# A change to a kernel

A Trainium2 kernel in Tile. Each change is traced through the code before it is run; then its result is given, and at the end why.

## The inputs

From the reference program:

~~~python
kernel_name = 'mk_adj_resnorm_d2_adj_1024_1dfe27'
def setup_inputs(seed: int = 0):
    np.random.seed(seed)
    _w = jnp.asarray
    def _rec_inputs():
        import jax
        import jax.numpy as jnp
        _gk = jax.random.key(seed)
        x = 7.22e-05 + 1 * jax.random.normal(jax.random.fold_in(_gk, 1), (2708, 1024), jnp.float32)
        _a = jax.random.bernoulli(jax.random.fold_in(_gk, 2), 0.00295421, (2708, 2708))
        _a = jnp.logical_or(_a, jnp.swapaxes(_a, -1, -2))
        _a = jnp.logical_or(_a, jnp.eye(2708, dtype=bool))
        adj = _a.astype(jnp.int32)
        return x, adj
    x, adj = _rec_inputs()
    def _L0_gnn_setup():
        import jax, jax.numpy as jnp
        import numpy as np
        N, D, O = (8192, 1024, 1024)
        key = jax.random.key(seed)
        ks = jax.random.split(key, 6)
        s = 1.0 / np.sqrt(D)
        x = jax.random.normal(ks[0], (N, D), dtype=jnp.float32)
        adj = jax.random.randint(ks[1], (N, N), 0, 2, dtype=jnp.int32)
        Wf = jax.random.normal(ks[2], (D, D), dtype=jnp.float32) * s
        Wg = jax.random.normal(ks[3], (D, D), dtype=jnp.float32) * s
        W = jax.random.normal(ks[4], (D, O), dtype=jnp.float32) * s
        bf = jnp.zeros((D,), dtype=jnp.float32)
        bg = jnp.zeros((D,), dtype=jnp.float32)
        bW = jnp.zeros((O,), dtype=jnp.float32)
        return {'x': x, 'adj': adj, 'Wf': Wf, 'bf': bf, 'Wg': Wg, 'bg': bg, 'W': W, 'bW': bW}
    _L0_gnn_all = _L0_gnn_setup()
    _L0_gnn_in = {k: v for k, v in _L0_gnn_all.items() if k in ('Wf', 'bf', 'Wg', 'bg', 'W', 'bW', )}
    del _L0_gnn_all
    def _L1_gnn_setup():
        import jax, jax.numpy as jnp
        import numpy as np
        N = 8192
        F_IN = 1024
        F_OUT = 1024
        ALPHA = 0.2
        NEG_INF = -9000000000000000.0
        key = jax.random.key(seed)
        k0, k1, k2, k3, k4 = jax.random.split(key, 5)
        input = jax.random.normal(k0, (N, F_IN), dtype=jnp.float32)
        W = jax.random.normal(k1, (F_IN, F_OUT), dtype=jnp.float32) * np.sqrt(2.0 / (F_IN + F_OUT)).astype(np.float32)
        a1 = jax.random.normal(k2, (F_OUT, 1), dtype=jnp.float32) * 0.05
        a2 = jax.random.normal(k3, (F_OUT, 1), dtype=jnp.float32) * 0.05
        adj = jax.random.randint(k4, (N, N), 0, 2, dtype=jnp.int32)
        return {'input': input, 'adj': adj, 'W': W, 'a1': a1, 'a2': a2}
    _L1_gnn_all = _L1_gnn_setup()
    _L1_gnn_in = {k: v for k, v in _L1_gnn_all.items() if k in ('W', 'a1', 'a2', )}
    del _L1_gnn_all
    return {
        "x": x,
        "adj": adj,
        "L0_gnn_Wf": _L0_gnn_in["Wf"],
        "L0_gnn_bf": _L0_gnn_in["bf"],
        "L0_gnn_Wg": _L0_gnn_in["Wg"],
        "L0_gnn_bg": _L0_gnn_in["bg"],
        "L0_gnn_W": _L0_gnn_in["W"],
        "L0_gnn_bW": _L0_gnn_in["bW"],
        "L1_gnn_W": _L1_gnn_in["W"],
        "L1_gnn_a1": _L1_gnn_in["a1"],
        "L1_gnn_a2": _L1_gnn_in["a2"],
    }
~~~

## The kernel

This version passes the check below. Parts that the changes do not touch are left out, as marked.

~~~python
from contextlib import ExitStack
import concourse.bass as bass
import concourse.tile as tile
from concourse import mybir
from concourse.masks import make_identity
from concourse._compat import with_exitstack
F32 = mybir.dt.float32
BF16 = mybir.dt.bfloat16
I32 = mybir.dt.int32
AF = mybir.ActivationFunctionType
ALU = mybir.AluOpType
AX = mybir.AxisListType
# ... lines 13 to 21 left out
        last = n - 128 * (nb - 1 - k) - 112 * k
# ... lines 23 to 25 left out
CAP = 40
NONE = 8192
# ... lines 28 to 45 left out
        self.tc, self.engine, self.last = tc, engine, None
# ... lines 47 to 80 left out
def listed_path(ctx, tc, x, adj, Wf, bf, Wg, bg, W, bW, W1, a1, a2, out):
    nc = tc.nc
    P = 128
    N, D = x.shape
    KC = D // P
    H = D // 512
    TW = D + 4
    NB = (N + P - 1) // P
    nsize = [min(P, N - P * b) for b in range(NB)]
    NG = (N + 31) // 32
    nrows = [32] + [P] * (NB - 1)
    valid = [N - 32 * (NG - 1)] + [P] * (NB - 1)
    start = [0] + [valid[0] + P * b for b in range(NB - 1)]
    groups = [[0]] + [list(range(g, g + 4)) for g in range(1, NG, 4)]
    QT = CAP // 4
    Q = 4
    assert len(TILES) == NG == 4 * NB - 3 and max(TILES) <= QT
    R0, R1 = 20, 33
    covers = lambda r: next(g for g in range(1, NG + 1, 4) if sum(TILES[:g]) >= r)
    NSL0 = covers(R1)
    pe, dve, act, pool, sp = (InOrder(tc, e) for e in (nc.tensor, nc.vector, nc.scalar, nc.gpsimd, nc.sync))
    const = ctx.enter_context(tc.tile_pool(name="const", bufs=1))
    small = ctx.enter_context(tc.tile_pool(name="small", bufs=3))
    dram = ctx.enter_context(tc.tile_pool(name="dram", bufs=1, space=bass.MemoryType.DRAM))
    ps_t = ctx.enter_context(tc.tile_pool(name="ps_t", bufs=2, space=bass.MemoryType.PSUM))
    ps_m = ctx.enter_context(tc.tile_pool(name="ps_m", bufs=2, space=bass.MemoryType.PSUM))
    ps_s = ctx.enter_context(tc.tile_pool(name="ps_s", bufs=1, space=bass.MemoryType.PSUM))
    LD = dram.tile([N * Q, QT], I32, name="LD")
# ... lines 109 to 148 stand in the diff
            in_offset=bass.IndirectOffsetOnAxis(ap=idx, axis=0), bounds_check=rows - 1, oob_is_err=False)
    wm = ctx.enter_context(tc.tile_pool(name="wm", bufs=1))
    M = wm.tile([P, KC, D], F32, name="M")
# ... lines 152 to 197 stand in the diff
            at = 0
            for n, a, b in BLOCKS:
                for k, (g0, g1) in ((0, a), (2, b)):
                    if g1 == g0 + 1:
                        nc.gpsimd.iota(h[:, at:at + n, k:k + 2], pattern=[[2, n], [1, 2]], base=g0,
                                       channel_multiplier=0, allow_small_or_imprecise_dtypes=True)
                    else:
# ... lines 205 to 212 stand in the diff
                    nc.gpsimd.tensor_copy(t, rest)
                    nc.gpsimd.dma_start(dst[i:i + 1], t)
                    if i < 2:
# ... lines 216 to 222 stand in the diff
                order += [(Wf, k)] + ([(Wg, k)] if k >= 4 else [])
            order += [(W1, k) for k in range(KC)]
            loaded = []
            def load_weights(upto):
                while len(loaded) < min(upto, len(order)):
                    w, k = order[len(loaded)]
                    t = stage.tile([P, D], F32, name="rows")
                    act.dma_start(t, w[k * P:(k + 1) * P, :])
                    loaded.append(t)
            at = iter(range(len(order)))
            def turned(dst):
                n = next(at)
                load_weights(n + 3)
                t = loaded[n]
                for k0 in range(0, KC, 4):
                    pt = ps_t.tile([P, 4, P], F32, name="pt")
# ... lines 239 to 352 stand in the diff
                    if r + 1 < CAP // 8:
                        nc.vector.match_replace(flat[:n], top, flat[:n], 0.0)
                j2 = cands.tile([P, CAP], F32, name="j2")
                nc.vector.tensor_scalar(j2[:n], L[:n, b, :], 0.0, 0.0, op0=ALU.is_gt, op1=ALU.add,
                                        accum_out=cnt[:n, b:b + 1])
# ... lines 358 to 440 stand in the diff
            pt = ps_t.tile([P, 4, P], F32, name="pt")
            at = slice(64, 64 + n) if halves and k0 and n < P else slice(0, n)
            for k in range(4):
                pe.transpose(pt[:, k, :n], rows[at, (k0 + k) * P:(k0 + k + 1) * P], ident[at, at])
            pts.append(pt)
        yield
        for k0, pt in zip(range(0, KC, 4), pts):
            if halves and k0 and n == P:
                for a, b in ((0, 64), (64, 0)):
                    act.copy(dst[:, k0:k0 + 4, a:a + 64], pt[:, :, b:b + 64])
            else:
                act.copy(dst[:, k0:k0 + 4, :n], pt[:, :, :n])
    def product(n, xT, w, row=None):
        pm = ps_m.tile([P, H, 512], F32, name="pm")
# ... lines 455 to 461 left out
    def half_product(pm, h, n, xT, w, row=None):
# ... lines 463 to 466 left out
    def two_products(n, xT, w, row=None):
        halves = [ps_m.tile([P, H, 512], F32, name="pm") for h in range(H)]
# ... lines 469 to 474 left out
    def split_product(xT, w, parts, row=None, pm=None):
        pm = ps_m.tile([P, H, 512], F32, name="pm") if pm is None else pm
        for h in range(H):
            c = slice(h * 512, (h + 1) * 512)
            if row is not None:
                pe.matmul(pm[:32, h, :], pick[:, row:row + 1].to_broadcast([P, 32]), rows3[:, c], start=True, stop=False)
            for k in range(KC // Q):
                for p in range(Q):
                    i = p * KC // Q + k
                    pe.matmul(pm[32 * p:32 * p + 32, h, :], xT[:, i, :32], w[:, i, c],
                              start=(k == 0 and (row is None or p > 0)), stop=(k + 1 == KC // Q))
        yield
        act.copy(parts, flat(pm))
        yield
        pm = ps_m.tile([P, H, 512], F32, name="pm")
        for h in range(H):
            pe.matmul(pm[:, h, :], rep, parts[:, h * 512:(h + 1) * 512], start=True, stop=True)
        return pm
# ... lines 493 to 498 left out
    flat = lambda pm: pm.rearrange("p h d -> p (h d)")
# ... lines 500 to 516 left out
        for _ in range(3):
# ... lines 518 to 529 left out
        units, at = [], 0
# ... lines 531 to 542 left out
    class Layer:
# ... lines 544 to 592 left out
        def sums(self, u, po, y):
            place = lambda k, h: 32 * ((k + 2 * h) % 4)
            def totals():
                pt = ps_t.tile([P, 4, P], F32, name="pt")
# ... lines 597 to 631 left out
            for h in range(H):
                rows = slice(0, P) if u.G == 4 else slice(place(0, h), place(0, h) + 32)
                c = slice(h * 512, (h + 1) * 512)
                act.activation(y[rows, c], po[rows, h, :], AF.Copy, scale=ri[rows, h:h + 1])
    def masked(u, ks=None):
# ... lines 637 to 641 left out
    class Halves(Layer):
        def soft(self, u, ks):
            k0, n = ks[0], len(ks)
            sc, shape = u.sc[:, k0:k0 + n, :], [P, n, u.T]
# ... lines 646 to 676 left out
        def sums(self, u, po, ks):
# ... lines 678 to 696 left out
        def out(self, u, po, ks, y):
            for rows in self.spans(ks):
                act.activation(y[rows], po[rows], AF.Copy, scale=u.ri[ks[0]][rows])
        def turn(self, y, ks, dst):
            pts = []
            for rows in self.spans(ks):
                pts.append(ps_t.tile([P, 4, P], F32, name="pt"))
                for c in range(4):
                    pe.transpose(pts[-1][:, c, rows], y[rows, c * P:(c + 1) * P], ident[rows, rows])
            yield
            n = 32 * len(ks)
            for h in range(H):
                act.copy(dst[:, 4 * h:4 * h + 4, 32 * ks[0]:32 * ks[0] + n], pts[h % len(pts)][:, :, 64 * h:64 * h + n])
    def load_lists(b):
        for g in groups[b]:
            gather(pool, SL[:, g, :], LD[:, :], idq[:, g:g + 1], N * Q)
    def spread(v, n, name):
        qd = small.tile([P, Q], F32, name=name)
# ... lines 715 to 723 stand in the diff
        seq = [1, 0, *range(2, NB)]
        units = cut(R0, 2, seq)
        lay = Layer(units, [ring], D, x, stp)
        xb, q, qd, F, Fr, xTs, yTs, Wp, y, Z = ({} for _ in range(10))
        def load_x(b):
            xb[b] = xp.tile([P, D], F32, name="xb") if b > 0 else zs[:, :D]
            gather(pool, xb[b][:nrows[b]], x, ids[:nrows[b], b:b + 1])
        def dot(a, v, n, col):
            j = jp.tile([P, D], BF16, name="j")
            dve.scalar_tensor_tensor(j[:n], a, 1.0, v[:n], op0=ALU.mult, op1=ALU.mult, accum_out=col)
        def q_dot(b):
            n = nrows[b]
            qs = small.tile([P, 1], F32, name="qs")
            dot(xb[b][:n], rb, n, qs[:n])
# ... lines 738 to 740 left out
            pt = ps_t.tile([P, 4, P], F32, name="pt")
# ... lines 742 to 745 left out
        def x_turn(b):
            xTs[b] = tp.tile([P, KC, P], F32, name="xT")
            for _ in turn(xb[b], nrows[b], xTs[b]):
                pass
        def f_product(b):
            F[b] = product(nrows[b], xTs.pop(b), M, 0)
        def replicate(b, k):
            Fr[b, k] = frp.tile([P, D], F32, name="Fr")
# ... lines 754 to 767 left out
        def close(b):
            n, m, z = nrows[b], valid[b], Z.pop(b)
            pm = Wp.pop(b)
            def add(h):
# ... lines 772 to 775 left out
            steps = norm(z, n, None if b + 1 < NB else add)
# ... lines 777 to 783 left out
            dot(z[:n, :D], u1b, n, f1[:n, b:b + 1])
            yield
            if z is not zs:
                pool.memset(z[:, D + 1:], 0.0)
            scatter(T1[:, :], ids[:m, b:b + 1], z[:m])
        def first_gathers(g0, g1):
            at = lay.first[g0]
            dve.tensor_scalar(SL0[:, at:at + g1 - g0], SL[:, g0:g1, :], float(N - 1), None, op0=ALU.min)
            lay.gathers()
        load_x(1)
        load_x(0)
        load_lists(1)
        load_lists(0)
        q_dot(1)
        q_dot(0)
# ... lines 799 to 804 stand in the diff
        lay.most = len(units[0].tiles)
        lay.gathers()
# ... lines 807 to 837 stand in the diff
        f_product(2)
        spread2 = q_spread(2)
# ... lines 840 to 845 stand in the diff
        for g in range(5, max(g for _, g, _ in lay.order[:lay.count]) + 1, 4):
            first_gathers(g, g + 4)
        soft(units[0])
        for _ in spread2:
            pass
        closing, loaded = iter(()), 3
        for k, u in enumerate(units):
            nxt = units[k + 1] if k + 1 < len(units) else None
# ... lines 854 to 857 left out
            po = ps_s.tile([P, H, 512], F32, name="po")
            y[b] = yp.tile([P, D], F32, name="y")
# ... lines 860 to 890 left out
                    Wp[back] = whole(split_product(yTs.pop(back)[0], Wt, frp.tile([P, D], F32, name="Fr"), 1))
# ... lines 892 to 903 left out
            yT = tp.tile([P, KC, P], F32, name="xT")
            steps = turn(y[b], nrows[b], yT, halves=True)
# ... lines 906 to 923 left out
        for _ in yTs[b][1]:
            pass
        Wp[b] = two_products(P, yTs.pop(b)[0], Wt, 1)
        for _ in closing:
            pass
        for _ in close(b):
            pass
    with ExitStack() as s1s:
        new_pool = lambda name, bufs: s1s.enter_context(tc.tile_pool(name=name, bufs=bufs))
        tp, yp = (new_pool(n, 2) for n in ("tp1", "yp1"))
# ... lines 934 to 951 left out
        pt = ps_t.tile([P, 4, P], F32, name="pt")
# ... lines 953 to 997 left out
            pt = ps_t.tile([P, 4, P], F32, name="pt")
# ... lines 999 to 1005 left out
        banks = ps_s.tile([P, H, 512], F32, name="po")
# ... lines 1007 to 1009 left out
                pm.append(ps_m.tile([P, H, 512], F32, name="pm"))
# ... lines 1011 to 1019 left out
        for n, (u, ks) in enumerate(parts):
# ... lines 1021 to 1055 left out
        for _ in turn_half(*turning):
            pass
        for _ in closing:
# ... lines 1059 to 1062 left out
        for _ in closing:
            pass
        for _ in close1(b, prod):
# ... lines 1066 to 1083 left out
):
    nc = tc.nc
    P = 128
    N, D = x.shape
    KC = D // P
    H = D // 512
    size = split_nodes(N)
    NB = len(size)
# ... lines 1092 to 1099 left out
    NG = len(groups)
    gw = [sum(size[i] for i in g) for g in groups]
    goff = [off[g[0]] for g in groups]
    const = ctx.enter_context(tc.tile_pool(name="const", bufs=1))
    small = ctx.enter_context(tc.tile_pool(name="small", bufs=2))
    dram = ctx.enter_context(tc.tile_pool(name="dram", bufs=1, space=bass.MemoryType.DRAM))
    ps_m = ctx.enter_context(tc.tile_pool(name="ps_m", bufs=2, space=bass.MemoryType.PSUM))
    ps_t = ctx.enter_context(tc.tile_pool(name="ps_t", bufs=2, space=bass.MemoryType.PSUM))
    ps_o = ctx.enter_context(tc.tile_pool(name="ps_o", bufs=2, space=bass.MemoryType.PSUM))
# ... lines 1109 to 1112 left out
    G = const.tile([P, KC * N], F32, name="G")
    gT = G.rearrange("p (k n) -> p k n", k=KC)
    ident = const.tile([P, P], F32, name="ident")
# ... lines 1116 to 1120 left out
    f1 = const.tile([P, NB], F32, name="f1")
    f2 = const.tile([P, NB], F32, name="f2")
    turn = [0]
# ... lines 1124 to 1131 left out
            pt = ps_t.tile([P, 4, P], F32, name="pt")
# ... lines 1133 to 1135 left out
    with tc.tile_pool(name="wring", bufs=8) as wring, tc.tile_pool(name="bwp", bufs=1) as bwp:
# ... lines 1137 to 1154 left out
                pm = ps_m.tile([P, 512], F32, name="pm")
# ... lines 1156 to 1189 left out
                pm = ps_m.tile([P, 512], F32, name="pm")
# ... lines 1191 to 1200 left out
            po = ps_o.tile([P, H, 512], F32, name="po")
# ... lines 1202 to 1219 left out
        t = att.tile([P, 512], I32, name="adj")
# ... lines 1221 to 1230 left out
        po = ps_o.tile([P, H, 512], F32, name="po")
        def turn_group(q):
            pt = ps_t.tile([P, 4, P], F32, name="pt")
# ... lines 1234 to 1256 left out
        rows = slice(off[i], off[i] + n)
# ... lines 1258 to 1284 left out
            pm = ps_m.tile([P, 512], F32, name="pm")
# ... lines 1286 to 1291 left out
    at = KC * D
# ... lines 1293 to 1314 left out
        po = attend(i, hooks)
# ... lines 1316 to 1325 left out
        po = ps_o.tile([P, H, 512], F32, name="po")
# ... lines 1327 to 1335 left out
        pt = ps_t.tile([P, 4, P], F32, name="pt")
# ... lines 1337 to 1356 left out
        po = attend(i, hooks)
# ... lines 1358 to 1361 left out
def kernel(**inputs):
# ... lines 1363 to 1369 left out
    for name in _INS:
        a = _np.ascontiguousarray(inputs[name])
        arrays[f"in_{name}_dram"] = a
        args.append(nc.dram_tensor(f"in_{name}_dram", a.shape, _mybir.dt.from_np(a.dtype), kind="ExternalInput").ap())
    for i, (shape, dtype) in enumerate(_OUTS):
        dt = _mybir.dt.from_np(_np.dtype(dtype))
        args.append(nc.dram_tensor(f"out_{i}_dram", shape, dt, kind="ExternalOutput").ap())
# ... lines 1377 to 1381 left out
~~~

## The check

Each version is built for the chip and then run in the instruction-level simulator with its race detector on. The run must end, and the outputs must be finite and agree with the reference within bounds. A version can fail by a data race, a semaphore race, a deadlock, NaN or inf, wrong values, a read of memory that it has not written, or a refusal by the build. The simulator fills memory that was never written with NaN and refuses most reads of bytes that still belong to an earlier tile. Tile gives a tile its slot at its first write; tiles of one tag take their slots in the order in which the code first writes them, while other ready work may be reordered; a deadlock over slots is found when the kernel is built.

## Change 1, to the kernel above

~~~diff
--- before.py
+++ after.py
@@ -109,40 +109,40 @@
     T1 = dram.tile([N, TW], F32, name="T1")
     X1S = dram.tile([N, D], F32, name="X1S")
     ident = const.tile([P, P], F32, name="ident")
-    make_identity(nc, ident)
     ones = const.tile([P, 1], F32, name="ones")
-    nc.gpsimd.memset(ones, 1.0)
     pick = const.tile([P, 2], BF16, name="pick")
-    nc.gpsimd.memset(pick, 0.0)
-    nc.gpsimd.memset(pick[0:3, 0:1], 1.0)
-    nc.gpsimd.memset(pick[32:35, 1:2], 1.0)
     stack = const.tile([P, 32], F32, name="stack")
     rep = const.tile([P, Q, 32], F32, name="rep")
     quad = const.tile([P, Q], F32, name="quad")
-    nc.gpsimd.memset(quad, 0.0)
-    for q in range(Q):
-        rows = slice(32 * q, 32 * q + 32)
-        nc.gpsimd.tensor_copy(stack[rows], ident[rows, rows])
-        nc.gpsimd.memset(quad[rows, q:q + 1], 1.0)
-    for q in range(Q):
-        nc.gpsimd.tensor_copy(rep[:, q, :], stack)
-    rep = rep.rearrange("p q i -> p (q i)")
     SL = const.tile([P, NG, QT], I32, name="SL")
     SL0 = const.tile([P, NSL0, QT], I32, name="SL0")
     ids = const.tile([P, NB], I32, name="ids")
-    nc.gpsimd.memset(ids[:, 0:1], 0)
     idq = const.tile([P, NG], I32, name="idq")
     flag = const.tile([1, 1], I32, name="flag")
     bad = const.tile([P, 4], F32, name="bad")
     f1 = const.tile([P, NB], F32, name="f1")
-    nc.gpsimd.memset(f1, 0.0)
     s0 = const.tile([P, 1], F32, name="s0")
+    cols = const.tile([P, 4, KC], F32, name="cols")
+    bgc, bfc, ac = cols[:, 0, :], cols[:, 1, :], cols[:, 2:4, :]
     rows3 = const.tile([P, D], BF16, name="rows3")
-    nc.gpsimd.memset(rows3, 0.0)
     c3, b3 = rows3[0:3], rows3[32:35]
     scores = [const.tile([P, Q, QT], F32, name=f"scores{i}") for i in range(2)]
-    for t in scores:
-        nc.gpsimd.memset(t, 0.0)
+    def constants():
+        nc.gpsimd.memset(ones, 1.0)
+        nc.gpsimd.memset(pick, 0.0)
+        nc.gpsimd.memset(pick[0:3, 0:1], 1.0)
+        nc.gpsimd.memset(pick[32:35, 1:2], 1.0)
+        nc.gpsimd.memset(quad, 0.0)
+        for q in range(Q):
+            rows = slice(32 * q, 32 * q + 32)
+            nc.gpsimd.tensor_copy(stack[rows], ident[rows, rows])
+            nc.gpsimd.memset(quad[rows, q:q + 1], 1.0)
+        for q in range(Q):
+            nc.gpsimd.tensor_copy(rep[:, q, :], stack)
+        nc.gpsimd.memset(ids[:, 0:1], 0)
+        nc.gpsimd.memset(f1, 0.0)
+        for t in scores:
+            nc.gpsimd.memset(t, 0.0)
     def gather(engine, dst, table, idx, rows=N):
         engine.indirect_dma_start(
             out=dst, out_offset=None, in_=table,
@@ -152,46 +152,70 @@
     rb = wm.tile([P, D], F32, name="rb")
     u1b = wm.tile([P, D], F32, name="u1b")
     u2b = wm.tile([P, D], F32, name="u2b")
+    s0s = ExitStack()
+    Wt = s0s.enter_context(tc.tile_pool(name="w0", bufs=1, side="right")).tile([P, KC, D], F32, name="Wt")
+    def u_product(h):
+        half = slice(h * 512, (h + 1) * 512)
+        pm = ps_m.tile([P, H, 512], F32, name="pm")
+        for i in range(KC):
+            for j in range(2):
+                pe.matmul(pm[64 * j:64 * j + 64, 0, :], ac[:, j, i:i + 1].to_broadcast([P, 64]),
+                          Wt[:, i, half], start=(i == 0), stop=(i == KC - 1))
+        def take():
+            for j, u in enumerate((u1b, u2b)):
+                mine, other = 64 * j, 64 - 64 * j
+                act.copy(u[mine:mine + 64, half], pm[mine:mine + 64, 0, :])
+                for q in (0, 32):
+                    act.copy(u[other + q:other + q + 32, half], pm[mine + q:mine + q + 32, 0, :])
+        return take
     NSEG, SEG = 20, 136
     NCL = QT + 1
     with tc.tile_pool(name="pre", bufs=1) as pre:
         iota = pre.tile([P, N], F32, name="iota")
         nc.gpsimd.iota(iota, pattern=[[-1, N]], base=NONE, channel_multiplier=0,
                        allow_small_or_imprecise_dtypes=True)
+        PART = 5 * SEG
+        last = N - P * (NB - 1)
+        assert last <= 32 and Q * PART >= N
+        far = pre.tile([P, 1], F32, name="far")
+        for q in range(Q):
+            nc.gpsimd.memset(far[32 * q:32 * q + 32], -float(PART * q))
+        make_identity(nc, ident)
         L = pre.tile([P, NB, CAP], F32, name="L")
         PL = pre.tile([P, NB, Q, QT], I32, name="PL")
         tot = pre.tile([P, NB], F32, name="tot")
+        tot2 = pre.tile([P, 1], F32, name="tot2")
         cnt = pre.tile([P, NB], F32, name="cnt")
         cls = pre.tile([P, NB], F32, name="cls")
         for t in (tot, cnt, cls):
             nc.vector.memset(t, -1.0)
         nc.vector.memset(L[:, NB - 1, :], 0.0)
+        nc.vector.memset(rows3, 0.0)
         none = pre.tile([P, 1], F32, name="none")
         nc.gpsimd.memset(none, float(NONE))
-        def ramp(name, count, step, base, dtype=F32, part=0):
-            t = pre.tile([P, count], dtype, name=name)
-            nc.gpsimd.iota(t, pattern=[[step, count]], base=base, channel_multiplier=part,
-                           allow_small_or_imprecise_dtypes=True)
-            return t
-        fours = ramp("fours", QT, 4, 0)
-        classes = ramp("classes", NCL, 1, 0)
-        lows = ramp("lows", 32, 1, 0)
+        fours = pre.tile([P, QT], F32, name="fours")
+        classes = pre.tile([P, NCL], F32, name="classes")
+        lows = pre.tile([P, 32], F32, name="lows")
         highs = pre.tile([P, NG], F32, name="highs")
-        rows512 = ramp("rows512", NB, 512, 0)
-        part4 = ramp("part4", 1, 0, 0, part=4)
+        rows512 = pre.tile([P, NB], F32, name="rows512")
+        part4 = pre.tile([P, 1], F32, name="part4")
         lower = pre.tile([P, P], BF16, name="lower")
-        nc.gpsimd.memset(lower, 1.0)
-        nc.gpsimd.affine_select(lower, lower, pattern=[[1, P]], compare_op=ALU.is_gt, fill=0.0,
-                                base=0, channel_multiplier=-1)
         early = pre.tile([P, NB, NB], F32, name="early")
-        nc.gpsimd.memset(early, 1.0)
-        nc.gpsimd.affine_select(early, early, pattern=[[1, NB], [-1, NB]], compare_op=ALU.is_gt, fill=0.0,
-                                base=0, channel_multiplier=0)
         onesb = pre.tile([P, P], BF16, name="onesb")
-        nc.gpsimd.memset(onesb, 1.0)
         qcol = pre.tile([P, 1], F32, name="qcol")
-        for q in range(Q):
-            nc.gpsimd.memset(qcol[32 * q:32 * q + 32], float(q))
+        def ramps():
+            for t, step, part in ((fours, 4, 0), (classes, 1, 0), (lows, 1, 0), (rows512, 512, 0), (part4, 0, 4)):
+                nc.gpsimd.iota(t, pattern=[[step, t.shape[1]]], base=0, channel_multiplier=part,
+                               allow_small_or_imprecise_dtypes=True)
+            nc.gpsimd.memset(lower, 1.0)
+            nc.gpsimd.affine_select(lower, lower, pattern=[[1, P]], compare_op=ALU.is_gt, fill=0.0,
+                                    base=0, channel_multiplier=-1)
+            nc.gpsimd.memset(early, 1.0)
+            nc.gpsimd.affine_select(early, early, pattern=[[1, NB], [-1, NB]], compare_op=ALU.is_gt, fill=0.0,
+                                    base=0, channel_multiplier=0)
+            nc.gpsimd.memset(onesb, 1.0)
+            for q in range(Q):
+                nc.gpsimd.memset(qcol[32 * q:32 * q + 32], float(q))
         def fill_highs():
             nc.gpsimd.memset(highs[:, 0:1], float(GROUPS[0]))
             h = highs[:, 1:].rearrange("p (b k) -> p b k", k=4)
@@ -205,8 +229,69 @@
                         for i, g in enumerate((g0, g1)):
                             nc.gpsimd.memset(h[:, at:at + 1, k + i:k + i + 1], float(g))
                 at += n
-        with tc.tile_pool(name="adjp", bufs=3) as adjp, tc.tile_pool(name="cands", bufs=2) as cands, \
-                tc.tile_pool(name="wt", bufs=1) as wt, tc.tile_pool(name="stage", bufs=3) as stage:
+        bc = lambda t, k, shape: t.unsqueeze(k).to_broadcast(shape)
+        def ranks():
+            eq = pre.tile([P, NB, NCL], F32, name="eq")
+            gt = pre.tile([P, NB, NCL], F32, name="gt")
+            nc.vector.tensor_tensor(eq, bc(cls, 2, [P, NB, NCL]), bc(classes, 1, [P, NB, NCL]), op=ALU.is_equal)
+            nc.vector.tensor_tensor(gt, bc(cls, 2, [P, NB, NCL]), bc(classes, 1, [P, NB, NCL]), op=ALU.is_gt)
+            sumb = pre.tile([P, 2, NCL], BF16, name="sumb")
+            with nc.allow_low_precision("sums of up to 22"):
+                nc.vector.tensor_reduce(sumb[:, 0, :], eq.rearrange("p b e -> p e b"), AX.X, ALU.add)
+                nc.vector.tensor_reduce(sumb[:, 1, :], gt.rearrange("p b e -> p e b"), AX.X, ALU.add)
+            pt = ps_t.tile([P, 4, P], F32, name="pt")
+            pe.matmul(pt[:, 0, :NCL], lower, sumb[:, 0, :], start=True, stop=False)
+            pe.matmul(pt[:, 0, :NCL], onesb, sumb[:, 1, :], start=False, stop=True)
+            same = pre.tile([P, NB, NB], F32, name="same")
+            nc.vector.tensor_tensor(same, bc(cls, 2, [P, NB, NB]), bc(cls, 1, [P, NB, NB]), op=ALU.is_equal)
+            nc.vector.tensor_mul(same, same, early)
+            rank = pre.tile([P, 2, NB], F32, name="rank")
+            nc.vector.tensor_reduce(rank[:, 0, :], same, AX.X, ALU.add)
+            nc.vector.tensor_tensor(eq, eq, bc(pt[:, 0, :NCL], 1, [P, NB, NCL]), op=ALU.mult)
+            nc.vector.tensor_reduce(rank[:, 1, :], eq, AX.X, ALU.add)
+            ranki = pre.tile([P, NB], I32, name="ranki")
+            nc.vector.tensor_add(ranki, rank[:, 0, :], rank[:, 1, :])
+            hl = pre.tile([P, 2, NB], I32, name="hl")
+            nc.vector.tensor_scalar(hl[:, 0, :], ranki, 5, None, op0=ALU.logical_shift_right)
+            nc.vector.tensor_scalar(hl[:, 1, :], ranki, 31, None, op0=ALU.bitwise_and)
+            hlf = pre.tile([P, 2, NB], F32, name="hlf")
+            nc.vector.tensor_copy(hlf, hl)
+            low = pre.tile([P, NB, 32], F32, name="low")
+            nc.vector.tensor_tensor(low, bc(hlf[:, 1, :], 2, [P, NB, 32]), bc(lows, 1, [P, NB, 32]), op=ALU.is_equal)
+            low4 = pre.tile([P, NB, 2, 32], BF16, name="low4")
+            act.activation(low4[:, :, 0, :], low, AF.Copy, scale=part4)
+            nc.vector.tensor_tensor(low4[:, :, 1, :], low, bc(rows512, 2, [P, NB, 32]), op=ALU.mult)
+            hot = pre.tile([P, NB, NG], BF16, name="hot")
+            for b0, b1 in ((0, NB // 2), (NB // 2, NB)):
+                shape = [P, b1 - b0, NG]
+                nc.vector.tensor_tensor(hot[:, b0:b1], bc(hlf[:, 0, b0:b1], 2, shape), bc(highs, 1, shape),
+                                        op=ALU.is_equal)
+            yield
+            pt = ps_t.tile([P, 4, P], F32, name="pt")
+            for b in range(NB):
+                n = nsize[b]
+                pe.matmul(pt[:64, 0, :NG], low4[:n, b].rearrange("p j i -> p (j i)"), hot[:n, b, :],
+                                 start=(b == 0), stop=(b == NB - 1))
+            at64 = pre.tile([64, NG], F32, name="at64")
+            nc.vector.tensor_copy(at64, pt[:64, 0, :NG])
+            pt = ps_t.tile([P, 4, P], F32, name="pt")
+            pe.matmul(pt[:, 0, :NG], rep[:64], at64, start=True, stop=True)
+            nc.vector.tensor_scalar(ids[:32, 0:1], pt[:32, 0, 0:1], 0.25, None, op0=ALU.mult)
+            nc.vector.tensor_scalar(idq, pt[:, 0, :NG], qcol, None, op0=ALU.add)
+            for q in range(Q):
+                rows = slice(32 * q, 32 * q + 32)
+                nc.vector.tensor_scalar(ids[rows, 1:], pt[rows, 0, 1:NG].rearrange("p (b g) -> p g b", g=Q)[:, q, :],
+                                        0.25, None, op0=ALU.mult)
+            t = pre.tile([P, NB], F32, name="badt")
+            nc.vector.scalar_tensor_tensor(t, tot, 1.0, cnt, op0=ALU.mult, op1=ALU.not_equal, accum_out=bad[:, 1:2])
+            t = pre.tile([P, NB], F32, name="badu")
+            nc.vector.tensor_scalar(t, cnt, 0.0, 0.0, op0=ALU.is_equal, op1=ALU.add, accum_out=bad[:, 2:3])
+            t = pre.tile([P, NB], F32, name="badv")
+            nc.vector.tensor_scalar(t, L[:, :, 0], float(NONE), 0.0, op0=ALU.is_gt, op1=ALU.add,
+                                    accum_out=bad[:, 3:4])
+            yield
+        with tc.tile_pool(name="cands", bufs=2) as cands, tc.tile_pool(name="stage", bufs=3) as stage, \
+                tc.tile_pool(name="adjp", bufs=3) as adjp, tc.tile_pool(name="wt", bufs=1) as wt:
             def row_parts(rest, dst):
                 for i in range(3):
                     t = pre.tile([1, 512], BF16, name="part", bufs=2)
@@ -216,7 +301,6 @@
                         nxt = pre.tile([1, 512], F32, name="rest", bufs=3)
                         nc.gpsimd.tensor_tensor(nxt, rest, t, op=ALU.subtract)
                         rest = nxt
-            WfT = wt.tile([P, KC, D], F32, name="WfT")
             half_tile = lambda: wt.tile([P, KC, 512], F32, name="halfT", bufs=2)
             order = [(Wg, k) for k in range(4)]
             for k in range(KC):
@@ -239,114 +323,78 @@
                     for i in range(4):
                         pe.transpose(pt[:, i, :], t[:, (k0 + i) * P:(k0 + i + 1) * P], ident)
                     act.copy(dst[:, k0:k0 + 4, :], pt)
+            late, WgT = [], {}
+            def m_product(k, h):
+                pm = ps_m.tile([P, H, 512], F32, name="pm")
+                for i in range(KC):
+                    if i == KC // 2:
+                        yield 2
+                    pe.matmul(pm[:, 0, :], Wt[:, i, k * P:(k + 1) * P], WgT[h][:, i, :],
+                              start=(i == 0), stop=(i == KC - 1))
+                late.append(lambda: act.copy(M[:, k, h * 512:(h + 1) * 512], pm[:, 0, :]))
+                yield 2
+            def c_product(h):
+                half = slice(h * 512, (h + 1) * 512)
+                pm = ps_m.tile([P, H, 512], F32, name="pm")
+                for i in range(KC):
+                    if i == KC // 2:
+                        yield 2
+                    pe.matmul(pm[0:64, 0, :], bfc[:, i:i + 1].to_broadcast([P, 64]), WgT[h][:, i, :],
+                              start=(i == 0), stop=(i == KC - 1))
+                    pe.matmul(pm[64:128, 0, :], bgc[:, i:i + 1].to_broadcast([P, 64]),
+                              Wt[:, i, half], start=(i == 0), stop=(i == KC - 1))
+                def take():
+                    crow = pre.tile([1, 512], F32, name="rest", bufs=3)
+                    act.copy(crow, pm[0:1, 0, :])
+                    act.copy(rb[64:128, half], pm[64:128, 0, :])
+                    for q in range(2):
+                        act.copy(rb[32 * q:32 * q + 32, half], pm[64 + 32 * q:96 + 32 * q, 0, :])
+                    row_parts(crow, c3[:, half])
+                late.append(take)
+                yield 2
             def weights():
-                late = []
-                def flush():
-                    while late:
-                        late.pop(0)()
-                def m_product(k, h):
-                    pm = ps_m.tile([P, H, 512], F32, name="pm")
-                    for i in range(KC):
-                        pe.matmul(pm[:, 0, :], WfT[:, i, k * P:(k + 1) * P], WgT[h][:, i, :],
-                                  start=(i == 0), stop=(i == KC - 1))
-                    late.append(lambda: act.copy(M[:, k, h * 512:(h + 1) * 512], pm[:, 0, :]))
-                def c_product(h):
-                    half = slice(h * 512, (h + 1) * 512)
-                    pm = ps_m.tile([P, H, 512], F32, name="pm")
-                    for i in range(KC):
-                        pe.matmul(pm[0:64, 0, :], bfc[:, i:i + 1].to_broadcast([P, 64]), WgT[h][:, i, :],
-                                  start=(i == 0), stop=(i == KC - 1))
-                        pe.matmul(pm[64:128, 0, :], bgc[:, i:i + 1].to_broadcast([P, 64]),
-                                  WfT[:, i, half], start=(i == 0), stop=(i == KC - 1))
-                    def take():
-                        crow = pre.tile([1, 512], F32, name="rest", bufs=3)
-                        act.copy(crow, pm[0:1, 0, :])
-                        act.copy(rb[64:128, half], pm[64:128, 0, :])
-                        for q in range(2):
-                            act.copy(rb[32 * q:32 * q + 32, half], pm[64 + 32 * q:96 + 32 * q, 0, :])
-                        row_parts(crow, c3[:, half])
-                    late.append(take)
-                def u_product(h, wT):
-                    half = slice(h * 512, (h + 1) * 512)
-                    pm = ps_m.tile([P, H, 512], F32, name="pm")
-                    for i in range(KC):
-                        for j in range(2):
-                            pe.matmul(pm[64 * j:64 * j + 64, 0, :], ac[:, j, i:i + 1].to_broadcast([P, 64]),
-                                      wT[:, i, :], start=(i == 0), stop=(i == KC - 1))
-                    def take():
-                        for j, u in enumerate((u1b, u2b)):
-                            mine, other = 64 * j, 64 - 64 * j
-                            act.copy(u[mine:mine + 64, half], pm[mine:mine + 64, 0, :])
-                            for q in (0, 32):
-                                act.copy(u[other + q:other + q + 32, half], pm[mine + q:mine + q + 32, 0, :])
-                    late.append(take)
                 four = pre.tile([32, P], F32, name="four")
                 for i, v in enumerate((bg, bf, a1, a2)):
                     act.dma_start(four[8 * i:8 * i + 8], v.rearrange("(k p) -> k p" if i < 2 else "(k p) o -> k (p o)", p=P))
-                cols = pre.tile([P, 4, KC], F32, name="cols")
-                bgc, bfc, ac = cols[:, 0, :], cols[:, 1, :], cols[:, 2:4, :]
-                WgT = {0: half_tile()}
+                WgT[0] = half_tile()
                 for k in range(4):
                     turned(WgT[0][:, :, k * P:(k + 1) * P])
+                    yield 1
                 pt = ps_t.tile([P, 4, P], F32, name="pt")
                 pe.transpose(pt[:, 0, :32], four, ident[:32, :32])
                 act.copy(cols.rearrange("p v k -> p (v k)"), pt[:, 0, :32])
-                yield
                 WgT[1] = half_tile()
                 for k in range(KC):
-                    flush()
-                    turned(WfT[:, :, k * P:(k + 1) * P])
+                    turned(Wt[:, :, k * P:(k + 1) * P])
+                    yield 1
                     if k >= 4:
                         turned(WgT[1][:, :, (k - 4) * P:(k - 3) * P])
-                    m_product(k, 0)
-                    if k in (2, 5):
-                        half = slice(k // 3 * 512, k // 3 * 512 + 512)
-                        brow = pre.tile([1, 512], F32, name="rest", bufs=3)
-                        act.dma_start(brow, bW[half].rearrange("(o d) -> o d", o=1))
-                        row_parts(brow, b3[:, half])
-                    yield
-                flush()
-                c_product(0)
+                        yield 1
+                    yield from m_product(k, 0)
+                for h in range(H):
+                    yield from c_product(h)
                 t = pre.tile([P, KC], F32, name="bfbg")
                 t1 = pre.tile([P, 1], F32, name="bfbg1")
                 nc.vector.scalar_tensor_tensor(t, bfc, 1.0, bgc, op0=ALU.mult, op1=ALU.mult, accum_out=t1)
                 pt = ps_t.tile([P, 4, P], F32, name="pt")
                 pe.matmul(pt[:, 0, 0:1], ones.to_broadcast([P, P]), t1, start=True, stop=True)
                 act.copy(s0, pt[:, 0, 0:1])
-                yield
-                W1T = None
                 for k in range(KC):
-                    flush()
-                    if k >= 4:
-                        W1T = W1T or half_tile()
-                        turned(W1T[:, :, (k - 4) * P:(k - 3) * P])
-                    m_product(k, 1)
-                    yield
-                flush()
-                c_product(1)
-                yield
-                flush()
-                u_product(0, W1T)
-                W1T = half_tile()
-                for k in range(4):
-                    turned(W1T[:, :, k * P:(k + 1) * P])
-                yield
-                flush()
-                u_product(1, W1T)
-                yield
-                flush()
-            def lists(b):
-                n = nsize[b]
-                t = adjp.tile([P, N], I32, name="adj")
-                sp.dma_start(t[:n], adj[b * P:b * P + n, :])
-                k = t.bitcast(F32)
-                act.activation(k[:n], t[:n], AF.Relu, accum_out=tot[:n, b:b + 1])
-                for cut in ([slice(0, 10 * SEG), slice(10 * SEG, N)] if b == 0 else [slice(0, N)]):
-                    nc.gpsimd.tensor_tensor(k[:n, cut], k[:n, cut], iota[:n, cut], op=ALU.mult)
-                cand = cands.tile([P, NSEG, 8], F32, name="cand")
-                for s in range(NSEG):
-                    nc.vector.max(cand[:n, s, :], k[:n, s * SEG:min((s + 1) * SEG, N)])
-                flat = cand.rearrange("p s e -> p (s e)")
+                    yield from m_product(k, 1)
+                    if k == 3:
+                        act.dma_start(u1b[0:1], bW.rearrange("(o d) -> o d", o=1))
+                for k in range(KC):
+                    turned(Wt[:, :, k * P:(k + 1) * P])
+                    yield 1
+            steps, spent = weights(), [0]
+            def work(upto):
+                while spent[0] < upto:
+                    old = list(late)
+                    late.clear()
+                    spent[0] += next(steps, upto)
+                    for take in old:
+                        take()
+            def best(b, n, flat):
                 for r in range(CAP // 8):
                     top = L[:n, b, r * 8:(r + 1) * 8]
                     nc.vector.max(top, flat[:n])
@@ -358,83 +406,78 @@
                 j3 = cands.tile([P, QT], F32, name="j3")
                 nc.vector.tensor_scalar(j3[:n], fours[:n], cnt[:n, b:b + 1], 0.0, op0=ALU.is_lt, op1=ALU.add,
                                         accum_out=cls[:n, b:b + 1])
+            def lists(b):
+                t = adjp.tile([P, N], I32, name="adj")
+                k = t.bitcast(F32)
+                cuts = [slice(0, 10 * SEG), slice(10 * SEG, N)] if b == 0 else [slice(0, N)]
+                for c in cuts:
+                    sp.dma_start(t[:, c], adj[b * P:(b + 1) * P, c])
+                for c, total in zip(cuts, (tot[:, b:b + 1], tot2)):
+                    act.activation(k[:, c], t[:, c], AF.Relu, accum_out=total)
+                for c in cuts:
+                    nc.gpsimd.tensor_tensor(k[:, c], k[:, c], iota[:, c], op=ALU.mult)
+                cand = cands.tile([P, NSEG, 8], F32, name="cand")
+                for s in range(NSEG):
+                    nc.vector.max(cand[:, s, :], k[:, s * SEG:min((s + 1) * SEG, N)])
+                best(b, P, cand.rearrange("p s e -> p (s e)"))
+            def short_lists():
+                t = u2b[:, :PART].bitcast(I32)
+                k, iota4 = u2b[:, :PART], u1b[:, :PART]
+                for q in range(Q):
+                    w = min(PART, N - PART * q)
+                    act.dma_start(t[32 * q:32 * q + last, :w], adj[N - last:N, q * PART:q * PART + w])
+                act.activation(iota4, iota[:, :PART], AF.Identity, bias=far)
+                cand4 = u2b[:, PART + 4 + Q * 40:PART + 4 + Q * 40 + 41]
+                act.activation(k, t, AF.Relu, accum_out=cand4[:, 40:41])
+                nc.gpsimd.tensor_tensor(k, k, iota4, op=ALU.mult)
+                for s in range(5):
+                    nc.vector.max(cand4[:, s * 8:s * 8 + 8], k[:, s * SEG:(s + 1) * SEG])
+                return cand4
+            def short_best(cand4):
+                tots, cand = u2b[:, PART:PART + Q], u2b[:, PART + 4:PART + 4 + Q * 40]
+                for q in range(Q):
+                    rows = slice(32 * q, 32 * q + last)
+                    sp.dma_start(cand[:last, 40 * q:40 * q + 40], cand4[rows, :40])
+                    sp.dma_start(tots[:last, q:q + 1], cand4[rows, 40:41])
+                return cand, tots
+            def short_end(cand, tots):
+                nc.vector.tensor_reduce(tot[:last, NB - 1:NB], tots[:last], AX.X, ALU.add)
+                best(NB - 1, last, cand)
             def keep_lists(b):
                 n = nsize[b]
                 act.activation(PL[:n, b], L[:n, b].rearrange("p (t q) -> p q t", q=Q), AF.Relu,
                                      scale=-1.0, bias=none[:n])
                 act.dma_start(LD.rearrange("(n q) t -> n (q t)", q=Q)[b * P:b * P + n, :],
                                     PL[:n, b].rearrange("p q t -> p (q t)"))
-            steps = weights()
-            for b in range(NB):
+            nc.vector.memset(u2b[:, :PART], 0.0)
+            cand4 = short_lists()
+            load_weights(1)
+            for b in range(NB - 1):
                 lists(b)
-                if b > 2:
-                    keep_lists(b - 3)
+                if b == 0:
+                    constants()
+                if b == 1:
+                    ramps()
+                if b == 2:
+                    tail = short_best(cand4)
+                if b == 3:
+                    short_end(*tail)
+                    nc.vector.tensor_add(tot[:, 0:1], tot[:, 0:1], tot2)
                 if b == 4:
                     fill_highs()
-                if b > 0:
-                    next(steps, None)
-            for b in range(NB - 3, NB):
+                if b > 3:
+                    keep_lists(b - 4)
+                work(4 * b + 6)
+            for b in (*range(NB - 5, NB - 2), NB - 1, NB - 2):
                 keep_lists(b)
-            for _ in steps:
-                pass
-        bc = lambda t, k, shape: t.unsqueeze(k).to_broadcast(shape)
-        eq = pre.tile([P, NB, NCL], F32, name="eq")
-        gt = pre.tile([P, NB, NCL], F32, name="gt")
-        nc.vector.tensor_tensor(eq, bc(cls, 2, [P, NB, NCL]), bc(classes, 1, [P, NB, NCL]), op=ALU.is_equal)
-        nc.vector.tensor_tensor(gt, bc(cls, 2, [P, NB, NCL]), bc(classes, 1, [P, NB, NCL]), op=ALU.is_gt)
-        sumb = pre.tile([P, 2, NCL], BF16, name="sumb")
-        with nc.allow_low_precision("sums of up to 22"):
-            nc.vector.tensor_reduce(sumb[:, 0, :], eq.rearrange("p b e -> p e b"), AX.X, ALU.add)
-            nc.vector.tensor_reduce(sumb[:, 1, :], gt.rearrange("p b e -> p e b"), AX.X, ALU.add)
-        pt = ps_t.tile([P, 4, P], F32, name="pt")
-        pe.matmul(pt[:, 0, :NCL], lower, sumb[:, 0, :], start=True, stop=False)
-        pe.matmul(pt[:, 0, :NCL], onesb, sumb[:, 1, :], start=False, stop=True)
-        same = pre.tile([P, NB, NB], F32, name="same")
-        nc.vector.tensor_tensor(same, bc(cls, 2, [P, NB, NB]), bc(cls, 1, [P, NB, NB]), op=ALU.is_equal)
-        nc.vector.tensor_mul(same, same, early)
-        rank = pre.tile([P, 2, NB], F32, name="rank")
-        nc.vector.tensor_reduce(rank[:, 0, :], same, AX.X, ALU.add)
-        nc.vector.tensor_tensor(eq, eq, bc(pt[:, 0, :NCL], 1, [P, NB, NCL]), op=ALU.mult)
-        nc.vector.tensor_reduce(rank[:, 1, :], eq, AX.X, ALU.add)
-        ranki = pre.tile([P, NB], I32, name="ranki")
-        nc.vector.tensor_add(ranki, rank[:, 0, :], rank[:, 1, :])
-        hl = pre.tile([P, 2, NB], I32, name="hl")
-        nc.vector.tensor_scalar(hl[:, 0, :], ranki, 5, None, op0=ALU.logical_shift_right)
-        nc.vector.tensor_scalar(hl[:, 1, :], ranki, 31, None, op0=ALU.bitwise_and)
-        hlf = pre.tile([P, 2, NB], F32, name="hlf")
-        nc.vector.tensor_copy(hlf, hl)
-        low = pre.tile([P, NB, 32], F32, name="low")
-        nc.vector.tensor_tensor(low, bc(hlf[:, 1, :], 2, [P, NB, 32]), bc(lows, 1, [P, NB, 32]), op=ALU.is_equal)
-        low4 = pre.tile([P, NB, 2, 32], BF16, name="low4")
-        act.activation(low4[:, :, 0, :], low, AF.Copy, scale=part4)
-        nc.vector.tensor_tensor(low4[:, :, 1, :], low, bc(rows512, 2, [P, NB, 32]), op=ALU.mult)
-        hot = pre.tile([P, NB, NG], BF16, name="hot")
-        for b0, b1 in ((0, NB // 2), (NB // 2, NB)):
-            shape = [P, b1 - b0, NG]
-            nc.vector.tensor_tensor(hot[:, b0:b1], bc(hlf[:, 0, b0:b1], 2, shape), bc(highs, 1, shape),
-                                    op=ALU.is_equal)
-        pt = ps_t.tile([P, 4, P], F32, name="pt")
-        for b in range(NB):
-            n = nsize[b]
-            pe.matmul(pt[:64, 0, :NG], low4[:n, b].rearrange("p j i -> p (j i)"), hot[:n, b, :],
-                             start=(b == 0), stop=(b == NB - 1))
-        at64 = pre.tile([64, NG], F32, name="at64")
-        nc.vector.tensor_copy(at64, pt[:64, 0, :NG])
-        pt = ps_t.tile([P, 4, P], F32, name="pt")
-        pe.matmul(pt[:, 0, :NG], rep[:64], at64, start=True, stop=True)
-        nc.vector.tensor_scalar(ids[:32, 0:1], pt[:32, 0, 0:1], 0.25, None, op0=ALU.mult)
-        nc.vector.tensor_scalar(idq, pt[:, 0, :NG], qcol, None, op0=ALU.add)
-        for q in range(Q):
-            rows = slice(32 * q, 32 * q + 32)
-            nc.vector.tensor_scalar(ids[rows, 1:], pt[rows, 0, 1:NG].rearrange("p (b g) -> p g b", g=Q)[:, q, :],
-                                    0.25, None, op0=ALU.mult)
-        t = pre.tile([P, NB], F32, name="badt")
-        nc.vector.scalar_tensor_tensor(t, tot, 1.0, cnt, op0=ALU.mult, op1=ALU.not_equal, accum_out=bad[:, 1:2])
-        t = pre.tile([P, NB], F32, name="badu")
-        nc.vector.tensor_scalar(t, cnt, 0.0, 0.0, op0=ALU.is_equal, op1=ALU.add, accum_out=bad[:, 2:3])
-        t = pre.tile([P, NB], F32, name="badv")
-        nc.vector.tensor_scalar(t, L[:, :, 0], float(NONE), 0.0, op0=ALU.is_gt, op1=ALU.add,
-                                accum_out=bad[:, 3:4])
+            work(89)
+            ranking = ranks()
+            next(ranking)
+            work(94)
+            next(ranking)
+            work(97)
+            for h in range(H):
+                row_parts(u1b[0:1, h * 512:(h + 1) * 512], b3[:, h * 512:(h + 1) * 512])
     def turn(rows, n, dst, halves=False):
         pts = []
         for k0 in range(0, KC, 4):
@@ -715,9 +758,8 @@
         dve.tensor_scalar(qd[:n], quad[:n], v, None, op0=ALU.mult)
         return qd
     ring = ctx.enter_context(tc.tile_pool(name="ring", bufs=1)).tile([P, R0, TW], F32, name="ring")
-    with ExitStack() as s0s:
+    with s0s:
         new_pool = lambda name, bufs: s0s.enter_context(tc.tile_pool(name=name, bufs=bufs))
-        Wt = new_pool("w0", 1).tile([P, KC, D], F32, name="Wt")
         tp, frp = new_pool("tp", 2), new_pool("frp", Q)
         stp, xp, yp, jp = (new_pool(n, 1) for n in ("stp0", "xp", "yp", "jp0"))
         zs = new_pool("zp", 1).tile([P, TW], F32, name="z")
@@ -799,6 +841,7 @@
         lay.most = len(units[0].tiles) // 2
         first_gathers(1, 5)
         x_turn(1)
+        takes = [u_product(0)]
         spread0, spread1 = q_spread(0), q_spread(1)
         next(spread1)
         load_x(2)
@@ -807,31 +850,40 @@
         load_lists(2)
         lay.most += len(units[1].tiles)
         first_gathers(0, 1)
-        x_turn(0)
         halves = two_products(P, xTs.pop(1), M, 0)
+        takes.pop()()
         pool.memset(zs[:, D:], 0.0)
         load_lists(3)
         next(spread0)
         for steps in (spread1, spread0):
             for _ in steps:
                 pass
+        xTs[0] = tp.tile([P, KC, P], F32, name="xT")
+        turn0 = turn(xb[0], nrows[0], xTs[0])
+        next(turn0)
+        for k in range(Q):
+            Fr[1, k] = frp.tile([P, D], F32, name="Fr")
+        def take_half(copy, ks, h):
+            c = slice(h * 512, (h + 1) * 512)
+            for k in ks:
+                for p in range(Q):
+                    copy(Fr[1, k][32 * p:32 * p + 32, c], halves[h][32 * k:32 * k + 32, h, :])
+        take_half(act.copy, (0, 1), 0)
+        take_half(dve.tensor_copy, (2, 3), 0)
+        take_half(act.copy, (0, 1), 1)
+        for _ in turn0:
+            pass
+        small_f = split_product(xTs.pop(0), M, yp.tile([P, D], F32, name="y"), 0,
+                                ps_s.tile([P, H, 512], F32, name="po"))
+        next(small_f)
         xTs[2] = tp.tile([P, KC, P], F32, name="xT")
         turn2 = turn(xb[2], nrows[2], xTs[2])
         next(turn2)
-        small_f = split_product(xTs.pop(0), M, yp.tile([P, D], F32, name="y"), 0,
-                                ps_s.tile([P, H, 512], F32, name="po"))
+        take_half(act.copy, (2, 3), 1)
+        for _ in turn2:
+            pass
         next(small_f)
-        for k in range(Q):
-            Fr[1, k] = frp.tile([P, D], F32, name="Fr")
-        for ks in ((0, 1), (2, 3)):
-            for h in range(H):
-                c = slice(h * 512, (h + 1) * 512)
-                for k in ks:
-                    for p in range(Q):
-                        act.copy(Fr[1, k][32 * p:32 * p + 32, c], halves[h][32 * k:32 * k + 32, h, :])
-            for _ in turn2:
-                pass
-        next(small_f)
+        takes = [u_product(1)]
         q_dot(2)
         load_x(3)
         load_lists(4)
@@ -840,6 +892,7 @@
         next(spread2)
         Fr[0, 0] = zs[:, :D]
         act.copy(Fr[0, 0], flat(whole(small_f)))
+        takes.pop()()
         act.dma_start(Wt, W.rearrange("(k p) d -> p k d", p=P))
         dots(units[0], 0, len(units[0].tiles))
         lay.most = len(lay.order)
~~~

### Trace

1. The hunks in order.
- Hunk 1: the GpSimd fills of `ones`, `pick`, `quad`, `stack`, `rep`, `ids`, `f1`, `scores` move into `constants()`. `cols` moves to `const`. `make_identity` and the `rows3` memset leave. `rep = rep.rearrange("p q i -> p (q i)")` is deleted.
- Hunk 2: `Wt` is allocated early in pool `w0` (`side="right"`). `u_product` moves out and reads `Wt[:, i, half]`. New tiles `far`, `tot2`. `rows3` is zeroed on VectorE. Iotas and masks move into `ramps()`.
- Hunk 3: the ranking becomes the generator `ranks()`; pool order changes.
- Hunk 4: `WfT` is removed; `Wt` takes its place.
- Hunk 5: `m_product`, `c_product`, `weights` yield costs; `work(upto)` drives them. W1 is turned into `Wt`; `bW` lands in `u1b[0:1]`.
- Hunk 6: block 0 of `adj` is loaded in two cuts; the last block goes through `short_lists`, `short_best`, `short_end` with `u1b`, `u2b` as scratch.
- Hunk 7: `with s0s`, `Wt` allocation removed there.
- Hunks 8 to 10: `u_product(0)`, `u_product(1)` run in layer 0 on tag `pm`; block 0's turn and the `Fr[1, k]` copies are reordered, some on VectorE.

2. What is `rep` after hunk 1? It is allocated as `const.tile([P, Q, 32], F32, name="rep")`, shape [128, 4, 32]. The passing code rebinds it to [128, 128] before any matmul. That rebinding is a minus line. The plus lines of `constants()` end with the `scores` memsets and hold only `nc.gpsimd.tensor_copy(rep[:, q, :], stack)`, which needs the 3-D form. No plus line in any hunk rearranges `rep`, and the printed kernel after the diff has no such line. The name stays bound to the 3-D tile.

3. Who reads it? In `ranks()`: `pe.matmul(pt[:, 0, :NG], rep[:64], at64, start=True, stop=True)`, with NG = (2708 + 31) // 32 = 85. In `split_product`, the other reader in the printed lines: `pe.matmul(pm[:, h, :], rep, parts[:, h * 512:(h + 1) * 512], ...)`. The second argument is `lhsT`. The Trainium skill, "TensorE: Matmul & The Clock Gate", gives a matmul as `lhsT.T @ rhs` with a stationary operand of at most 128 by 128, [K, M]. Before: `rep[:64]` is [64, 128], `at64` [64, 85], output [128, 85]. After: `rep[:64]` is [64, 4, 32], a rank-3 operand against an output of 128 partitions.
The bytes are unchanged: steps 32 and 1 over 4 by 32 elements cover the same 128 contiguous floats per partition. So the values cannot differ if the instruction is emitted; the only exposure is the shape check at build. Every other stationary operand with two free dims in the printed code is flattened first: `low4[:n, b].rearrange("p j i -> p (j i)")` sits seven lines above this matmul, and `flat(pm)` and `cand.rearrange` do likewise. The Trainium skill does not say whether a plain matmul takes a rank-3 stationary operand; the one 3-D weight form it names belongs to DoubleRow. This is the open fault.

4. Does the cost count reach every step of `weights()`? Costs: four `yield 1` give 4; the loop over k gives 8 + 4 + 8 × 4 = 44, total 48; two `c_product` give 56; eight `m_product(k, 1)` give 88; eight W1 turns give 96. NB = 22, so the loop's last call is `work(4 * 20 + 6)` = 86. `work(89)` ends after W1 turn 0; `work(94)` after turn 5; `work(97)` runs turns 6 and 7, then exhausts the generator. The last `late` entry, `M[:, 7, 512:]`, is appended at 88 and taken in the step to 89. `order` has 4 + 12 + 8 = 24 entries and `turned` is called 4 + 8 + 4 + 8 = 24 times, in matching order.

5. Slots of `pm` (2) in the prologue. m(k) first writes `pm`, yields at i = 4; the take of m(k−1) is issued right after that step. Tile n therefore needs only the take of n−2, already issued. For c(0), c(1), m(0,1): the take of c(0) is issued after the first half of c(1), before m(0,1) writes. Two live tiles at most.

6. Is `Wt` complete when read? m(k, 0) reads columns k·128 to (k+1)·128, turned just before. `c_product` reads halves after all eight turns. The W1 turns overwrite `Wt` after m(7,1) in trace order, and `act.dma_start(Wt, W...)` follows `u_product(1)`; Tile tracks both write-after-read pairs. `cols` is written before `c_product(0)`; `ones` is set at b = 0, long before cost 56.

7. `short_lists`: PART = 680, last = 2708 − 2688 = 20, widths 680, 680, 680, 668. `nc.vector.memset(u2b[:, :PART], 0.0)` precedes the DMAs, so the rows 20 to 31 of each quadrant and the 12 spare columns are zero. `iota4` = 8192 − j − 680q, the same key as `iota` at column 680q + j. `cand4` spans columns 844 to 885, `tots` 680 to 684, `cand` 684 to 844: disjoint, below 1024. `short_end` reads only `[:last]`, which eight DMAs write. `fours` is filled by `ramps()` at b = 1, yet `best(0, ...)` runs inside `lists(0)` and `best(1, ...)` inside `lists(1)`.

8. That last point is followed through. `best` holds the context line `nc.vector.tensor_scalar(j3[:n], fours[:n], cnt[:n, b:b + 1], 0.0, op0=ALU.is_lt, op1=ALU.add, accum_out=cls[:n, b:b + 1])`. The loop reads `lists(b)`, then `if b == 0: constants()`, then `if b == 1: ramps()`. `lists` ends in `best(b, P, ...)`. In trace order: `lists(0)` reads `fours`, `lists(1)` reads `fours`, then `ramps()` issues the iota that first writes it. Before the change `fours = ramp("fours", QT, 4, 0)` wrote it ahead of the loop; now `fours = pre.tile([P, QT], F32, name="fours")` only allocates. Dependencies come from trace order, so the iota becomes a write after these two reads and is held behind them. The read at b = 0 touches a [128, 10] tile that has had no write, on every schedule. An `is_lt` on such data would yield 0 or 1 rather than NaN, and `cls` of blocks 0 and 1 would be wrong, but the read of unwritten bytes comes first.

9. Remaining places. `tot[:, 0]` gains `tot2` at b = 3. `keep_lists` covers 0 to 16 in the loop, then 17, 18, 19, 21, 20. `row_parts` reads `u1b[0:1]` before `take()` of `u_product(0)` overwrites it. In layer 0 `u_product(0)` holds one `pm` slot; `two_products` lines are left out, and the freeing `act.copy` set waits only on earlier matmuls. `u_product(1)` needs `halves[0]` released, whose reads are issued earlier; `f_product(2)` and the final `split_product` tile against its take depend on lines left out. `w0` closes inside the life of `ring`, opened later; `side="right"` addresses that. Space: `Wt` replaces `WfT`, both 32 KiB.

10. Ranking. The certain fault is step 8: `fours` is read by `best(0)` and `best(1)` before `ramps()` writes it. The rank-3 `rep` of step 3 is only a possible build refusal and leaves values intact. A tile read before its first write may also be refused at build, since the slot comes at the first write. The forecast is a read of never-written memory at the `j3` instruction of block 0, with a build refusal second.

Verdict before the run: it reads memory that it has not written, or goes out of bounds (chance of passing: 4 in 100).

### Result

The version deadlocked.

~~~text
DeadlockException: Deadlock detected!
Tile pm_2125 (needed by I-2126, InstMatmult from kernel.py::50) is waiting for a slot of tag 'pm' (without tag= or offset=, a tile's tag is its name) of pool 'ps_m' (bufs=2); all of that tag's slots are held by pm_2066, pm_2104.
If the tiles on a line above must be live at the same time, raise bufs= for their tag or give some of them another tag.
  line 1430, in kernel: with _tile.TileContext(nc) as tc:
~~~

## Trying a fix

The message: `pm_2125`, first written by the matmul I-2126, finds both slots of `ps_m` held by `pm_2066` and `pm_2104`. In layer 0 the printed order is `u_product(1)`, `f_product(2)`, then `whole(small_f)`, whose `split_product` takes a third `pm`. These are likely 2066, 2104 and 2125; the body of `product` is left out. `F[2]` is still wanted, so only the u tile can leave, but its `takes.pop()()` follows `act.copy(Fr[0, 0], ...)`. The `act` queue is in order: that copy waits for the third tile, and the freeing copies wait behind it. The change added the u tile and that order. The take must precede the copy; moving it keeps the two slots. Separately, step 8's `fours` needs its iota before `lists(0)`.

~~~diff
--- before.py
+++ after.py
@@ -195,4 +195,6 @@
         nc.gpsimd.memset(none, float(NONE))
         fours = pre.tile([P, QT], F32, name="fours")
+        nc.gpsimd.iota(fours, pattern=[[4, QT]], base=0, channel_multiplier=0,
+                       allow_small_or_imprecise_dtypes=True)
         classes = pre.tile([P, NCL], F32, name="classes")
         lows = pre.tile([P, 32], F32, name="lows")
@@ -205,5 +207,5 @@
         qcol = pre.tile([P, 1], F32, name="qcol")
         def ramps():
-            for t, step, part in ((fours, 4, 0), (classes, 1, 0), (lows, 1, 0), (rows512, 512, 0), (part4, 0, 4)):
+            for t, step, part in ((classes, 1, 0), (lows, 1, 0), (rows512, 512, 0), (part4, 0, 4)):
                 nc.gpsimd.iota(t, pattern=[[step, t.shape[1]]], base=0, channel_multiplier=part,
                                allow_small_or_imprecise_dtypes=True)
@@ -892,6 +894,6 @@
         next(spread2)
         Fr[0, 0] = zs[:, :D]
+        takes.pop()()
         act.copy(Fr[0, 0], flat(whole(small_f)))
-        takes.pop()()
         act.dma_start(Wt, W.rearrange("(k p) d -> p k d", p=P))
         dots(units[0], 0, len(units[0].tiles))
~~~

The copies out of `u_product(1)` now need only finished matmuls, so their slot frees before the third `pm` is written; `F[2]` keeps the other. `fours` is written before block 0 reads it. No tile or byte is added. The rank-3 `rep` got through tracing, since the deadlock appears on leaving the context, but a later stage could still refuse it. Left-out lines hold the remaining risk; a pass is more likely than not. Chance of passing: 70 in 100.

The patched version passed the check.

The pass bears out the three-tile cycle and shows that the build takes the rank-3 `rep`; the `fours` hunk was not run alone, nor was the patched version run on a chip. The patch cures the deadlock. It gives up issuing the `Fr[0, 0]` copy before the six copies of `take()`, and the late fill of `fours`. "The body of `product` is left out" needs one correction: its first line, `pm = ps_m.tile(...)`, is printed.

## Why change 1 failed

The rule comes from the message and the code: where two live tiles fill a tag, the tile that comes third needs a release that does not itself wait for that tile; here the release stood on `act` behind the third tile's reader. Before the change `u_product` ran in the prologue, so only two `pm` tiles were live here. For `fours`, the rule is trace order: a read takes what earlier writes left, and `ramp("fours", QT, 4, 0)` used to stand ahead of the loop.

On a chip. The build stops while the instructions are being ordered, so no program exists and nothing reaches a chip.

The trace in hindsight. Step 9 stopped at the fault: "`f_product(2)` and the final `split_product` tile against its take depend on lines left out". All three allocations were printed: in `u_product`, as the first line of `product`, and after the second `yield` of `split_product`. So were `bufs=2` and `takes.pop()()` below the `Fr[0, 0]` copy. The count of live tiles made in step 5 for the prologue was not repeated here.

Step 10 ranked a simulator fault first without excluding a slot deadlock, which the build meets earlier.

The early read of `fours` in step 8 holds in the code, but no run shows its outcome, since the patched version mends it together with the deadlock. The rank-3 `rep` of step 3 stays in the patched version, so the build accepts it. The `low4` rearrange is five lines above that matmul, not seven, and `flat(pm)` and `cand.rearrange` are not stationary operands. Step 5 times the take of m(k−1) correctly only for h = 1; for h = 0 it is issued earlier, after the turn into `Wt`, which leaves the bound of two live tiles intact.

To carry over. When a change moves a PSUM product with a deferred evacuation into another phase, list every tile of that tag first written before the evacuation, including those allocated when a generator resumes, and compare the count with `bufs`. Where it exceeds `bufs`, check that the freeing copy does not wait for the newest tile, for instance by standing on its engine behind a reader of that tile.
